# DLRM embedding lookup, pairwise dot products and three-layer top network

A Trainium2 kernel in raw Bass, and a series of changes to it. Each change is traced through the code, then its result is given.

The kernel runs four tiles of 128 samples, with one hand-written program per engine and semaphores as the only ordering between them. GPSIMD gathers 22 embedding vectors per sample into `vecs`; the four `HOT` tables are instead looked up once, by matmuls of one-hot matrices with three bf16 parts of each table. The tensor engine transposes the vectors in six `UNITS` through two `ps_t` banks, and the vector and scalar engines copy even and odd units into `xT`. Dot products of four samples at a time go through `ps_g` into `gram`, where partition 32g + m of chunk c holds the product of vectors m and 4c + g. `layer1` multiplies `gram` by pair weights `w1p` and `denseT` by `w1d`, and two more layers produce one output per sample.

## The inputs

The reference program's inputs, by name, type and shape:

~~~text
r_dense_proj: float32 [512, 128]
ids: int32 [512, 26]
tbl_0: float32 [1000, 128]
tbl_1: float32 [1250, 128]
tbl_2: float32 [125000, 128]
tbl_3: float32 [12500, 128]
tbl_4: float32 [1250, 128]
tbl_5: float32 [1250, 128]
tbl_6: float32 [1250, 128]
tbl_7: float32 [1250, 128]
tbl_8: float32 [1250, 128]
tbl_9: float32 [1000, 128]
tbl_10: float32 [1250, 128]
tbl_11: float32 [12500, 128]
tbl_12: float32 [1000, 128]
tbl_13: float32 [1250, 128]
tbl_14: float32 [12500, 128]
tbl_15: float32 [12500, 128]
tbl_16: float32 [1000, 128]
tbl_17: float32 [1000, 128]
tbl_18: float32 [12500, 128]
tbl_19: float32 [1000, 128]
tbl_20: float32 [12500, 128]
tbl_21: float32 [12500, 128]
tbl_22: float32 [1000, 128]
tbl_23: float32 [12500, 128]
tbl_24: float32 [1250, 128]
tbl_25: float32 [1000, 128]
W_top1: float32 [607, 512]
b_top1: float32 [512]
W_top2: float32 [512, 256]
b_top2: float32 [256]
W_top3: float32 [256, 1]
~~~

## The kernel

This version passes the check below.

~~~python
import concourse.bass as bass
from concourse import mybir
from contextlib import ExitStack
def dlrm_tower(nc, dense, ids, ids_t, tables, w1, b1, w2, b2, w3, y_out):
    fp32 = mybir.dt.float32
    bf16 = mybir.dt.bfloat16
    int32 = mybir.dt.int32
    ALU = mybir.AluOpType
    ACT = mybir.ActivationFunctionType
    P = 128
    B, D = dense.shape
    F = len(tables)
    NV = F + 1
    H1, H2 = w2.shape
    TILES = B // P
    OC1, OC2 = H1 // P, H2 // P
    PAIRS = NV * (NV - 1) // 2
    HOT = [17, 20, 23, 26]
    HOT_STEP = HOT[1] - HOT[0]
    ROWS = tables[HOT[0] - 1].shape[0]
    PC = 8
    RP = ROWS // PC
    assert all(tables[v - 1].shape[0] == ROWS for v in HOT) and RP * PC == ROWS and RP <= P and ROWS < 2 ** 15
    ORDER = [v for v in range(F, -1, -1) if v not in HOT]
    UNITS = [ORDER[i:i + 4] for i in range(0, len(ORDER), 4)]
    NU = len(UNITS)
    HEAD_UNITS = 4
    PAIR_UNITS = 2
    HEAD_AFTER = [[0], [1, 2], [3]] + [[] for _ in HOT[3:]]
    assert NU % PAIR_UNITS == 0
    def pair_columns(i):
        vs = [v for k in range(PAIR_UNITS * i, PAIR_UNITS * (i + 1)) for v in UNITS[k] if v > 0]
        return slice(min(vs) - 1, max(vs))
    SLOTS = 32
    QUAD = P // SLOTS
    CH = -(-NV // QUAD)
    SPAN = 128
    RQ = 1024 // SPAN
    FILLS = P // QUAD // RQ
    FILLED = FILLS // 2
    DVE_SAMPLES, ACT_SAMPLES = (0, 1), (2, 3)
    def pair_row(n, m):
        return D + n * NV - n * (n + 1) // 2 + m - n - 1
    ids_v = ids.rearrange("(t p) f -> t p f", p=P)
    dense_v = dense.rearrange("(t p) d -> t p d", p=P)
    ctx = ExitStack()
    with ctx:
        def sb(name, shape, dt=fp32):
            return ctx.enter_context(nc.sbuf_tensor(name, shape, dt))
        def pb(name, shape):
            return ctx.enter_context(nc.psum_tensor(name, shape, fp32))
        def sem(name):
            return ctx.enter_context(nc.semaphore(name))
        ident = sb("ident", [P, P])
        idx = sb("idx", [P, F], int32)
        vecs = sb("vecs", [P, NV, D])
        xT = sb("xT", [P, P, SLOTS])
        denseT = sb("denseT", [P, P])
        gram = sb("gram", [P, CH, P])
        w1p = sb("w1p", [P, CH, H1])
        w1d = sb("w1d", [P, 2, H1])
        w2s = sb("w2s", [P, OC1, H2])
        w3s = sb("w3s", [P, OC2])
        b1s = sb("b1s", [P, OC1])
        b2s = sb("b2s", [P, OC2])
        h1 = sb("h1", [P, OC1, P])
        h2 = sb("h2", [P, OC2, P])
        y_row = sb("y_row", [1, B])
        hot_ids = sb("hot_ids", [P, len(HOT), B], int32)
        hot_ids16 = sb("hot_ids16", [P, len(HOT), B], mybir.dt.int16)
        hot_table = sb("hot_table", [RP, len(HOT), PC, D])
        row_int = sb("row_int", [P, PC], int32)
        row_no = sb("row_no", [P, PC])
        hot_part = sb("hot_part", [RP, len(HOT), 3, PC, D], bf16)
        hot_left = sb("hot_left", [RP, 2, PC, D])
        one_hot = sb("one_hot", [RP, len(HOT), PC, B], bf16)
        zero = sb("zero", [P, 1])
        hotT = sb("hotT", [P, B, len(HOT)])
        ps_t = [pb(f"ps_t{i}", [P, 4, P]) for i in range(2)]
        ps_g = [pb(f"ps_g{i}", [P, RQ, SPAN]) for i in range(2)]
        ps_m = [pb(f"ps_m{i}", [P, 4, P]) for i in range(2)]
        ps_h1 = [ps_m[o // 2][:, o % 2, :] for o in range(OC1)]
        ps_h2 = [ps_g[o][:, 0, :] for o in range(OC2)]
        ps_y = ps_m[0][0:1, 2, :]
        ps_hot = [ps_g[j // 2][:, j % 2 * 4:j % 2 * 4 + 4, :].rearrange("p a b -> p (a b)") for j in range(len(HOT))]
        w1p_zeroed = sem("w1p_zeroed")
        xT_zeroed = sem("xT_zeroed")
        ident_zero = sem("ident_zero")
        ident_ready = sem("ident_ready")
        rows_counted = sem("rows_counted")
        row_no_ready = sem("row_no_ready")
        hot_ids16_ready = sem("hot_ids16_ready")
        idx_in = [sem(f"idx_in{i}") for i in range(NU // PAIR_UNITS)]
        dense_in = sem("dense_in")
        gathers_begun = sem("gathers_begun")
        gathered = [sem(f"gathered{k}") for k in range(NU)]
        hot_ids_in = [sem(f"hot_ids_in{j}") for j in range(len(HOT))]
        hot_table_in = [sem(f"hot_table_in{j}") for j in range(len(HOT))]
        part_hi = sem("part_hi")
        part_left = sem("part_left")
        part_mid = sem("part_mid")
        part_lo = sem("part_lo")
        zero_ready = sem("zero_ready")
        one_hot_ready = sem("one_hot_ready")
        hot_sums = sem("hot_sums")
        hot_moved = sem("hot_moved")
        hot_placed = sem("hot_placed")
        w1d_in = sem("w1d_in")
        w1d_added = sem("w1d_added")
        denseT_ready = sem("denseT_ready")
        w1p_in = sem("w1p_in")
        w2_in = sem("w2_in")
        bias_in = sem("bias_in")
        transposed = sem("transposed")
        xT_dve = sem("xT_dve")
        xT_act = sem("xT_act")
        dots = [sem(f"dots{r}") for r in range(2)]
        gram_dve = [sem(f"gram_dve{r}") for r in range(2)]
        gram_act = [sem(f"gram_act{r}") for r in range(2)]
        h1_sums = [sem(f"h1_sums{i}") for i in range(2)]
        h1_dve = sem("h1_dve")
        h1_act = sem("h1_act")
        h2_sums = [sem(f"h2_sums{o}") for o in range(2)]
        h2_dve = sem("h2_dve")
        h2_act = sem("h2_act")
        y_sums = sem("y_sums")
        y_copied = sem("y_copied")
        y_stored = sem("y_stored")
        def evacuate_unit(copy, k):
            vs = UNITS[k]
            a = 0
            while a < len(vs):
                e = a + 1
                while e < len(vs) and vs[e] == vs[e - 1] - 1:
                    e += 1
                lo = len(vs) - e
                src = ps_t[k % 2][:, lo:lo + e - a, :].rearrange("p v b -> p b v")
                last = copy(xT[:, :, vs[e - 1]:vs[a] + 1], src)
                a = e
            return last
        def evacuate_gram(copy, i, samples):
            for s in samples:
                own = ps_g[i % 2][SLOTS * s:SLOTS * (s + 1), :, 0:QUAD * QUAD * CH]
                own = own.rearrange("p q (s c g) -> p s g c q", s=QUAD, g=QUAD)[:, s]
                for g in range(QUAD):
                    dst = gram[SLOTS * g:SLOTS * (g + 1), :, i * RQ * QUAD:(i + 1) * RQ * QUAD]
                    dst = dst.rearrange("p c (q s) -> p s c q", s=QUAD)[:, s]
                    last = copy(dst, own[:, g])
            return last
        def wait(eng, signal, value):
            if not isinstance(value, int) or value > 0:
                eng.wait_ge(signal, value)
        block = ctx.enter_context(nc.Block())
        @block.sync
        def _(sp):
            def load_idx(t, i):
                cols = pair_columns(i)
                sp.dma_start(idx[:, cols], ids_v[t][:, cols]).then_inc(idx_in[i], 16)
            def load_dense(t):
                sp.dma_start(vecs[:, 0, :], dense_v[t]).then_inc(dense_in, 16)
            load_idx(0, 0)
            for j, v in enumerate(HOT):
                sp.dma_start(hot_ids[:, j, :], ids_t[v - 1:v, :].to_broadcast([P, B])).then_inc(hot_ids_in[j], 16)
                sp.dma_start(hot_table[:, j, :, :], tables[v - 1].rearrange("(p c) d -> p c d", c=PC)
                             ).then_inc(hot_table_in[j], 16)
                if j == 0:
                    for i in range(1, NU // PAIR_UNITS):
                        load_idx(0, i)
            load_dense(0)
            sp.dma_start(w1d[:, 0, :], w1[0:D, :]).then_inc(w1d_in, 16)
            sp.dma_start(w1d[:, 1, :], w1[D + PAIRS:D + PAIRS + D, :]).then_inc(w1d_in, 16)
            with nc.allow_non_contiguous_dma(reason="biases and the last layer, once, under 2 KB each"):
                sp.dma_start(b1s[:, :], b1.rearrange("(c p) -> p c", p=P)).then_inc(bias_in, 16)
                sp.dma_start(b2s[:, :], b2.rearrange("(c p) -> p c", p=P)).then_inc(bias_in, 16)
                sp.dma_start(w2s[:, :, :], w2.rearrange("(c p) n -> p c n", p=P)).then_inc(w2_in, 16)
                sp.dma_start(w3s[:, :], w3.rearrange("(c p) o -> p (c o)", p=P)).then_inc(w2_in, 16)
            sp.wait_ge(w1p_zeroed, 1)
            for n in range(F):
                p0 = SLOTS * (n % QUAD) + n + 1
                sp.dma_start(w1p[p0:p0 + F - n, n // QUAD, :],
                             w1[pair_row(n, n + 1):pair_row(n, F) + 1, :]).then_inc(w1p_in, 16)
            for t in range(1, TILES):
                for i in range(NU // PAIR_UNITS):
                    sp.wait_ge(transposed, NU * (t - 1) + PAIR_UNITS * (i + 1))
                    load_idx(t, i)
                load_dense(t)
            sp.wait_ge(y_copied, TILES)
            sp.dma_start(y_out.rearrange("b o -> o b"), y_row[:, :]).then_inc(y_stored, 16)
            sp.wait_ge(y_stored, 16)
        @block.gpsimd
        def _(pool):
            nc.gpsimd.memset(ident[:], 0.0).then_inc(ident_zero, 1)
            nc.gpsimd.iota(row_int[:], pattern=[[1, PC]], base=0, channel_multiplier=PC).then_inc(rows_counted, 1)
            pool.wait_ge(ident_zero, 1)
            nc.gpsimd.affine_select(out=ident[:], in_=ident[:], compare_op=ALU.not_equal, fill=1.0, base=0,
                                    pattern=[[-1, P]], channel_multiplier=1).then_inc(ident_ready, 1)
            def gather_tile(t):
                for k in range(NU):
                    if k % PAIR_UNITS == 0:
                        pool.wait_ge(idx_in[k // PAIR_UNITS], 16 * (t + 1))
                        pool.sem_inc(gathers_begun, 1)
                    for v in UNITS[k]:
                        if v > 0:
                            nc.gpsimd.indirect_dma_start(
                                vecs[:, v, :], None, tables[v - 1],
                                bass.IndirectOffsetOnAxis(ap=idx[:, v - 1:v].bitcast(mybir.dt.uint32), axis=0),
                            ).then_inc(gathered[k], 16)
            gather_tile(0)
            with pool.Fori(1, TILES) as t:
                gather_tile(t)
        @block.tensor
        def _(pe):
            xT_moved = [xT_dve, xT_act]
            def look_up(j):
                pe.wait_ge(one_hot_ready, j + 1)
                for i, part_ready in enumerate((part_hi, part_mid, part_lo)):
                    pe.wait_ge(part_ready, j + 1)
                    for c in range(PC):
                        last = nc.tensor.matmul(ps_hot[j], hot_part[:, j, i, c, :], one_hot[:, j, c, :],
                                                start=(i == 0 and c == 0), stop=(i == 2 and c == PC - 1))
                last.then_inc(hot_sums, 1)
            def transpose_unit(t, k):
                pe.wait_ge(gathered[k], 16 * len([v for v in UNITS[k] if v > 0]) * (t + 1))
                if 0 in UNITS[k]:
                    pe.wait_ge(dense_in, 16 * (t + 1))
                wait(pe, xT_moved[k % 2], (NU // 2) * t + k // 2)
                for i, v in enumerate(reversed(UNITS[k])):
                    last = nc.tensor.matmul(ps_t[k % 2][:, i, :], vecs[:, v, :], ident[:], start=True, stop=True,
                                            is_transpose=True)
                last.then_inc(transposed, 1)
            def dot_products(t):
                pe.wait_ge(xT_dve, (NU // 2) * (t + 1))
                pe.wait_ge(xT_act, (NU // 2) * (t + 1))
                pe.wait_ge(hot_placed, t + 1)
                for i in range(FILLS):
                    wait(pe, gram_dve[i % 2], FILLED * t + i // 2)
                    wait(pe, gram_act[i % 2], FILLED * t + i // 2)
                    for q in range(RQ):
                        b = (i * RQ + q) * QUAD
                        m = xT[:, b:b + QUAD, :].rearrange("p b s -> p (b s)")
                        n = xT[:, b:b + QUAD, 0:CH * QUAD]
                        last = nc.tensor.matmul(ps_g[i % 2][:, q, 0:QUAD * QUAD * CH], m, n, start=True, stop=True)
                    last.then_inc(dots[i % 2], 1)
            def h1_add(w, x, start=False, stop=False):
                for o in range(OC1):
                    last = nc.tensor.matmul(ps_h1[o], w[:, o * P:(o + 1) * P], x, start=start and o % 2 == 0,
                                            stop=stop and o % 2 == 1, skip_group_check=True)
                    if stop and o % 2 == 1:
                        last.then_inc(h1_sums[o // 2], 1)
            def layer1(t):
                pe.wait_ge(w1d_added, 1)
                wait(pe, y_copied, t)
                pe.wait_ge(denseT_ready, t + 1)
                h1_add(w1d[:, 0, :], denseT[:], start=True)
                pe.wait_ge(w1p_in, 16 * F)
                for r in range(2):
                    pe.wait_ge(gram_dve[r], FILLED * (t + 1))
                    pe.wait_ge(gram_act[r], FILLED * (t + 1))
                for c in range(CH):
                    h1_add(w1p[:, c, :], gram[:, c, :], stop=(c == CH - 1))
            def layer2(t):
                pe.wait_ge(w2_in, 32)
                for c in range(OC1):
                    pe.wait_ge(h1_dve if c < 2 else h1_act, 2 * t + c % 2 + 1)
                    if c < 3:
                        for o in range(OC2):
                            nc.tensor.matmul(ps_h2[o], w2s[:, c, o * P:(o + 1) * P], h1[:, c, :],
                                             start=(c == 0), stop=False)
                    else:
                        for o in range(OC2):
                            nc.tensor.matmul(ps_h2[o], w2s[:, c, o * P:(o + 1) * P], h1[:, c, :], start=False,
                                             stop=True).then_inc(h2_sums[o], 1)
            def layer3(t):
                for c in range(OC2):
                    pe.wait_ge(h2_dve if c == 0 else h2_act, t + 1)
                    last = nc.tensor.matmul(ps_y, w3s[:, c:c + 1], h2[:, c, :], start=(c == 0), stop=(c == OC2 - 1))
                last.then_inc(y_sums, 1)
            def tile(t, then_next):
                for k in range(HEAD_UNITS, NU):
                    transpose_unit(t, k)
                dot_products(t)
                if then_next:
                    transpose_unit(t + 1, 0)
                    transpose_unit(t + 1, 1)
                layer1(t)
                if then_next:
                    transpose_unit(t + 1, 2)
                layer2(t)
                if then_next:
                    transpose_unit(t + 1, 3)
                layer3(t)
            pe.wait_ge(ident_ready, 1)
            for j in range(len(HOT)):
                look_up(j)
                for k in HEAD_AFTER[j]:
                    transpose_unit(0, k)
            tile(0, True)
            with pe.Fori(1, TILES - 1) as t:
                tile(t, True)
            tile(TILES - 1, False)
        @block.vector
        def _(dve):
            copy = nc.vector.tensor_copy
            def build_one_hot(j):
                dve.wait_ge(hot_ids_in[j], 16)
                copy(hot_ids16[:, j, :], hot_ids[:, j, :]).then_inc(hot_ids16_ready, 1)
                dve.wait_ge(hot_ids16_ready, j + 1)
                for c in range(PC):
                    last = nc.vector.tensor_scalar(one_hot[:, j, c, :], hot_ids16[0:RP, j, :], row_no[0:RP, c:c + 1],
                                                   None, ALU.is_equal)
                last.then_inc(one_hot_ready, 1)
            def take_hi(j):
                dve.wait_ge(part_hi, j + 1)
                nc.vector.tensor_tensor(hot_left[:, j % 2], hot_table[:, j], hot_part[:, j, 0],
                                        ALU.subtract).then_inc(part_left, 1)
            def take_mid(j):
                dve.wait_ge(part_mid, j + 1)
                nc.vector.tensor_tensor(hot_part[:, j, 2], hot_left[:, j % 2], hot_part[:, j, 1],
                                        ALU.subtract).then_inc(part_lo, 1)
            def move_units(t, first, end):
                for k in range(first, end):
                    if k % 2 == 0:
                        dve.wait_ge(transposed, NU * t + k + 1)
                        evacuate_unit(copy, k).then_inc(xT_dve, 1)
            def move_gram(t):
                for i in range(FILLS):
                    dve.wait_ge(dots[i % 2], FILLED * t + i // 2 + 1)
                    evacuate_gram(copy, i, DVE_SAMPLES).then_inc(gram_dve[i % 2], 1)
            def tile(t, then_next):
                move_units(t, HEAD_UNITS, NU)
                move_gram(t)
                if then_next:
                    move_units(t + 1, 0, 2)
                dve.wait_ge(h1_sums[0], t + 1)
                for o in range(2):
                    nc.vector.tensor_scalar(h1[:, o, :], ps_h1[o], b1s[:, o:o + 1], 0.0, ALU.add,
                                            ALU.max).then_inc(h1_dve, 1)
                if then_next:
                    move_units(t + 1, 2, 3)
                dve.wait_ge(h2_sums[0], t + 1)
                nc.vector.tensor_scalar(h2[:, 0, :], ps_h2[0], b2s[:, 0:1], 0.0, ALU.add, ALU.max).then_inc(h2_dve, 1)
                if then_next:
                    move_units(t + 1, 3, HEAD_UNITS)
                dve.wait_ge(y_sums, t + 1)
                copy(y_row[:, bass.ts(t, P)], ps_y).then_inc(y_copied, 1)
            nc.vector.memset(zero[:], 0.0).then_inc(zero_ready, 1)
            nc.vector.memset(xT[:, :, NV:SLOTS], 0.0).then_inc(xT_zeroed, 1)
            dve.wait_ge(rows_counted, 1)
            copy(row_no[:], row_int[:]).then_inc(row_no_ready, 1)
            dve.wait_ge(row_no_ready, 1)
            build_one_hot(0)
            take_hi(0)
            for j in range(len(HOT)):
                if j + 1 < len(HOT):
                    build_one_hot(j + 1)
                take_mid(j)
                if j + 1 < len(HOT):
                    take_hi(j + 1)
                if j > 0:
                    for k in HEAD_AFTER[j - 1]:
                        move_units(0, k, k + 1)
            dve.wait_ge(w1d_in, 32)
            nc.vector.tensor_tensor(w1d[:, 0, :], w1d[:, 0, :], w1d[:, 1, :], ALU.add).then_inc(w1d_added, 1)
            dve.wait_ge(bias_in, 32)
            tile(0, True)
            with dve.Fori(1, TILES - 1) as t:
                tile(t, True)
            tile(TILES - 1, False)
        @block.scalar
        def _(act):
            copy = nc.scalar.copy
            def place_hot(t):
                copy(xT[:, :, HOT[0]:HOT[-1] + 1:HOT_STEP], hotT[:, bass.ts(t, P), :]).then_inc(hot_placed, 1)
            def move_units(t, first, end):
                for k in range(first, end):
                    if k % 2 == 1:
                        act.wait_ge(transposed, NU * t + k + 1)
                        evacuate_unit(copy, k).then_inc(xT_act, 1)
                        if k == NU - 1:
                            copy(denseT[:], ps_t[k % 2][:, 0, :]).then_inc(denseT_ready, 1)
            def move_gram(t):
                for i in range(FILLS):
                    act.wait_ge(dots[i % 2], FILLED * t + i // 2 + 1)
                    evacuate_gram(copy, i, ACT_SAMPLES).then_inc(gram_act[i % 2], 1)
            def tile(t, then_next):
                move_units(t, HEAD_UNITS, NU)
                move_gram(t)
                if then_next:
                    move_units(t + 1, 0, 2)
                act.wait_ge(h1_sums[1], t + 1)
                for o in range(2, OC1):
                    nc.scalar.activation(h1[:, o, :], ps_h1[o], ACT.Relu, bias=b1s[:, o:o + 1]).then_inc(h1_act, 1)
                if then_next:
                    move_units(t + 1, 2, 3)
                act.wait_ge(h2_sums[1], t + 1)
                nc.scalar.activation(h2[:, 1, :], ps_h2[1], ACT.Relu, bias=b2s[:, 1:2]).then_inc(h2_act, 1)
                if then_next:
                    move_units(t + 1, 3, HEAD_UNITS)
                    place_hot(t + 1)
            def round_hi(j):
                act.wait_ge(hot_table_in[j], 16)
                copy(hot_part[:, j, 0], hot_table[:, j]).then_inc(part_hi, 1)
            def round_mid(j):
                act.wait_ge(part_left, j + 1)
                copy(hot_part[:, j, 1], hot_left[:, j % 2]).then_inc(part_mid, 1)
            act.wait_ge(zero_ready, 1)
            copy(w1p[:], zero[:].unsqueeze(2).to_broadcast([P, CH, H1])).then_inc(w1p_zeroed, 1)
            round_hi(0)
            round_mid(0)
            round_hi(1)
            act.wait_ge(xT_zeroed, 1)
            for j in range(len(HOT)):
                if j + 1 < len(HOT):
                    round_mid(j + 1)
                if j + 2 < len(HOT):
                    round_hi(j + 2)
                act.wait_ge(hot_sums, j + 1)
                copy(hotT[:, :, j], ps_hot[j]).then_inc(hot_moved, 1)
                for k in HEAD_AFTER[j]:
                    move_units(0, k, k + 1)
            act.wait_ge(hot_moved, len(HOT))
            place_hot(0)
            act.wait_ge(bias_in, 32)
            tile(0, True)
            with act.Fori(1, TILES - 1) as t:
                tile(t, True)
            tile(TILES - 1, False)
def kernel(**inputs):
    import numpy as np
    import concourse.bacc as bacc
    from concourse.bass_utils import run_bass_kernel_spmd
    nc = bacc.Bacc("TRN2", target_bir_lowering=False, num_devices=1)
    fields = inputs["ids"].shape[1]
    names = ["r_dense_proj", "ids"] + [f"tbl_{i}" for i in range(fields)]
    names += ["W_top1", "b_top1", "W_top2", "b_top2", "W_top3"]
    arrays, aps = {}, {}
    for name in names:
        a = np.ascontiguousarray(inputs[name])
        arrays[f"in_{name}"] = a
        aps[name] = nc.dram_tensor(f"in_{name}", a.shape, mybir.dt.from_np(a.dtype), kind="ExternalInput").ap()
    arrays["in_ids_t"] = np.ascontiguousarray(np.asarray(inputs["ids"]).T)
    ids_t = nc.dram_tensor("in_ids_t", arrays["in_ids_t"].shape, mybir.dt.from_np(arrays["in_ids_t"].dtype),
                           kind="ExternalInput").ap()
    batch = inputs["ids"].shape[0]
    y = nc.dram_tensor("y", (batch, 1), mybir.dt.float32, kind="ExternalOutput").ap()
    dlrm_tower(nc, aps["r_dense_proj"], aps["ids"], ids_t, [aps[f"tbl_{i}"] for i in range(fields)],
               aps["W_top1"], aps["b_top1"], aps["W_top2"], aps["b_top2"], aps["W_top3"], y)
    result = run_bass_kernel_spmd(nc, [arrays], core_ids=[0])
    return result.results[0]["y"]
~~~

## The check

Each version is built for the chip and then run in the instruction-level simulator with its race detector on. The run must end, and the outputs must be finite and agree with the reference within bounds. A version can fail by a data race (a PSUM bank conflict among them), a semaphore race, a deadlock, NaN or inf, wrong values, a read of memory that it has not written, or a refusal by the build. The simulator fills memory that was never written with NaN and refuses most reads of bytes that still belong to an earlier tile.

## Change 1, to the kernel above

~~~diff
--- before.py
+++ after.py
@@ -34,11 +34,17 @@
     SLOTS = 32
     QUAD = P // SLOTS
     CH = -(-NV // QUAD)
+    PACKED = (CH + 1) // 2
     SPAN = 128
     RQ = 1024 // SPAN
     FILLS = P // QUAD // RQ
     FILLED = FILLS // 2
     DVE_SAMPLES, ACT_SAMPLES = (0, 1), (2, 3)
+    def moved(c):
+        return CH - c, QUAD * c + 1, NV - QUAD * c - 1
+    for c in range(PACKED, CH):
+        into, row, rows = moved(c)
+        assert 0 < into < PACKED and rows <= QUAD * into + 1
     def pair_row(n, m):
         return D + n * NV - n * (n + 1) // 2 + m - n - 1
     ids_v = ids.rearrange("(t p) f -> t p f", p=P)
@@ -57,7 +63,7 @@
         xT = sb("xT", [P, P, SLOTS])
         denseT = sb("denseT", [P, P])
         gram = sb("gram", [P, CH, P])
-        w1p = sb("w1p", [P, CH, H1])
+        w1p = sb("w1p", [P, PACKED, H1])
         w1d = sb("w1d", [P, 2, H1])
         w2s = sb("w2s", [P, OC1, H2])
         w3s = sb("w3s", [P, OC2])
@@ -117,6 +123,7 @@
         dots = [sem(f"dots{r}") for r in range(2)]
         gram_dve = [sem(f"gram_dve{r}") for r in range(2)]
         gram_act = [sem(f"gram_act{r}") for r in range(2)]
+        packed = sem("packed")
         h1_sums = [sem(f"h1_sums{i}") for i in range(2)]
         h1_dve = sem("h1_dve")
         h1_act = sem("h1_act")
@@ -176,14 +183,29 @@
                 sp.dma_start(w3s[:, :], w3.rearrange("(c p) o -> p (c o)", p=P)).then_inc(w2_in, 16)
             sp.wait_ge(w1p_zeroed, 1)
             for n in range(F):
-                p0 = SLOTS * (n % QUAD) + n + 1
-                sp.dma_start(w1p[p0:p0 + F - n, n // QUAD, :],
+                c, p0 = n // QUAD, n + 1
+                if c >= PACKED:
+                    into, row, _ = moved(c)
+                    c, p0 = into, p0 - row
+                p0 += SLOTS * (n % QUAD)
+                sp.dma_start(w1p[p0:p0 + F - n, c, :],
                              w1[pair_row(n, n + 1):pair_row(n, F) + 1, :]).then_inc(w1p_in, 16)
+            def pack(t):
+                for r in range(2):
+                    sp.wait_ge(gram_dve[r], FILLED * (t + 1))
+                    sp.wait_ge(gram_act[r], FILLED * (t + 1))
+                for c in range(PACKED, CH):
+                    into, row, rows = moved(c)
+                    for g in range(0, P, SLOTS):
+                        sp.dma_start(gram[g:g + rows, into, :], gram[g + row:g + row + rows, c, :]
+                                     ).then_inc(packed, 16)
             for t in range(1, TILES):
                 for i in range(NU // PAIR_UNITS):
                     sp.wait_ge(transposed, NU * (t - 1) + PAIR_UNITS * (i + 1))
                     load_idx(t, i)
                 load_dense(t)
+                pack(t - 1)
+            pack(TILES - 1)
             sp.wait_ge(y_copied, TILES)
             sp.dma_start(y_out.rearrange("b o -> o b"), y_row[:, :]).then_inc(y_stored, 16)
             sp.wait_ge(y_stored, 16)
@@ -256,8 +278,10 @@
                 for r in range(2):
                     pe.wait_ge(gram_dve[r], FILLED * (t + 1))
                     pe.wait_ge(gram_act[r], FILLED * (t + 1))
-                for c in range(CH):
-                    h1_add(w1p[:, c, :], gram[:, c, :], stop=(c == CH - 1))
+                for c in range(PACKED):
+                    if c == 1:
+                        pe.wait_ge(packed, 16 * QUAD * (CH - PACKED) * (t + 1))
+                    h1_add(w1p[:, c, :], gram[:, c, :], stop=(c == PACKED - 1))
             def layer2(t):
                 pe.wait_ge(w2_in, 32)
                 for c in range(OC1):
@@ -404,7 +428,7 @@
                 act.wait_ge(part_left, j + 1)
                 copy(hot_part[:, j, 1], hot_left[:, j % 2]).then_inc(part_mid, 1)
             act.wait_ge(zero_ready, 1)
-            copy(w1p[:], zero[:].unsqueeze(2).to_broadcast([P, CH, H1])).then_inc(w1p_zeroed, 1)
+            copy(w1p[:], zero[:].unsqueeze(2).to_broadcast([P, PACKED, H1])).then_inc(w1p_zeroed, 1)
             round_hi(0)
             round_mid(0)
             round_hi(1)
~~~

The change folds the upper chunks of `gram` into unused rows of lower ones by DMAs in `pack`, and shrinks `w1p` to `PACKED` chunks with its rows placed to match. Two things are to be checked: whether `pack`'s copies are ordered by `packed` against `layer1` and the next tile's `evacuate_gram`, and whether the rows from `moved` pair each dot product with its own `w1p` weight.

`pack(t)` waits for `gram_dve` and `gram_act` at 2(t + 1), so all four fills are in `gram`. It then issues 3 × 4 DMAs of 16, or 192 on `packed`, from chunks 4 to 6 into chunks 1 to 3. The loads before it on the sync engine wait for nothing later than tile t's transposes, which come before those fills. Tile t + 1's DMAs need fills that the tensor engine starts after `layer1(t)`, so `packed` at 192(t + 1) is tile t's full count, which the Trainium skill ("DMA: Bandwidth & Descriptors") equates with landed data. `layer1` waits for it before chunk 1; chunk 0 is no destination.

The next `evacuate_gram` waits on `dots` from later matmuls, and matmuls complete in program order (the Trainium skill, "TensorE: Matmul & The Clock Gate"). It therefore follows the copies and `layer1`'s reads.

`moved` gives (3, 17, 10), (2, 21, 6) and (1, 25, 2) for chunks 4, 5 and 6. The product of m and n = 4c + g lands on row 32g + m - `row`; the weights of n start, with m = n + 1, at `n + 1 - row` in the same quadrant, so each pair meets its weight. The overwritten rows have m ≤ 4·`into` ≤ n, which carried zero weights. Unused rows keep zeros from `w1p_zeroed`.

Verdict: it passes the check.

Result: the version passed the check.

## Change 2, to the kernel above

~~~diff
--- before.py
+++ after.py
@@ -21,9 +21,12 @@
     PC = 8
     RP = ROWS // PC
     assert all(tables[v - 1].shape[0] == ROWS for v in HOT) and RP * PC == ROWS and RP <= P and ROWS < 2 ** 15
-    ORDER = [v for v in range(F, -1, -1) if v not in HOT]
-    UNITS = [ORDER[i:i + 4] for i in range(0, len(ORDER), 4)]
+    LATE = [3, 2, 1]
+    EARLY = [v for v in range(F, 0, -1) if v not in HOT + LATE] + [0]
+    UNITS = [EARLY[i:i + 4] for i in range(0, len(EARLY), 4)] + [LATE]
     NU = len(UNITS)
+    DENSE_UNIT = NU - 2
+    assert DENSE_UNIT % 2 == 0 and 0 in UNITS[DENSE_UNIT]
     HEAD_UNITS = 4
     PAIR_UNITS = 2
     HEAD_AFTER = [[0], [1, 2], [3]] + [[] for _ in HOT[3:]]
@@ -34,6 +37,7 @@
     SLOTS = 32
     QUAD = P // SLOTS
     CH = -(-NV // QUAD)
+    assert max(LATE) < QUAD
     SPAN = 128
     RQ = 1024 // SPAN
     FILLS = P // QUAD // RQ
~~~

The change regroups the transposed vectors so that 3, 2 and 1 form the last unit and vector 0 closes the unit before it, named `DENSE_UNIT`. Two things are to be checked: whether `evacuate_unit` pairs each run of the new `UNITS` with its slots in `ps_t`, and whether the scalar engine's copy into `denseT` reads the `ps_t` slot that holds vector 0.

`EARLY` has 20 entries, so `UNITS` is five units of four followed by `[3, 2, 1]`. Unit 4 is `[6, 5, 4, 0]`, and `transpose_unit` writes `reversed(UNITS[k])`, so slots 0 to 3 of `ps_t[0]` hold vectors 0, 4, 5, 6. `evacuate_unit` finds the run 6, 5, 4 with `lo` = 1 and copies slots 1 to 3 to `xT` columns 4 to 6. The run 0 has `lo` = 0 and takes slot 0. Unit 5 is one run with `lo` = 0, from slots 0 to 2 to columns 1 to 3. Every vector reaches its own column.

`denseT` is written under `if k == NU - 1:`, which is k = 5, from `ps_t[k % 2][:, 0, :]`, which is slot 0 of `ps_t[1]`. That slot holds vector 1, the first of 1, 2, 3. Vector 0 was in `ps_t[0]`. `DENSE_UNIT` appears only in its definition and its assertion and steers no copy.

`layer1` therefore multiplies `w1d`, the summed weights of the dense input, by the first table's embedding. Every sample's hidden sums are wrong, and so is `y_out`.

Verdict: it gives wrong values.

Result: the version gave wrong values.

~~~text
output 0 (512, 1): relative error 9.141e-01 (under 2e-2 is asked for); farthest at (233, 0): 0.033853910863399506 for 0.8291754722595215
~~~

## Change 3, to the kernel above

~~~diff
--- before.py
+++ after.py
@@ -114,6 +114,7 @@
         transposed = sem("transposed")
         xT_dve = sem("xT_dve")
         xT_act = sem("xT_act")
+        xT_late = sem("xT_late")
         dots = [sem(f"dots{r}") for r in range(2)]
         gram_dve = [sem(f"gram_dve{r}") for r in range(2)]
         gram_act = [sem(f"gram_act{r}") for r in range(2)]
@@ -126,8 +127,8 @@
         y_sums = sem("y_sums")
         y_copied = sem("y_copied")
         y_stored = sem("y_stored")
-        def evacuate_unit(copy, k):
-            vs = UNITS[k]
+        def evacuate_unit(copy, k, samples=slice(0, P)):
+            vs = sorted(UNITS[k])
             a = 0
             while a < len(vs):
                 e = a + 1
~~~

The change allocates a semaphore `xT_late`, gives `evacuate_unit` a `samples` parameter with a default, and makes it walk each unit's vectors in ascending order. Two things are to be checked: whether all `P` samples of each vector reach `xT` before `xT_dve` or `xT_act` is raised, and whether `lo` selects the `ps_t` slot into which `transpose_unit` wrote the vector being copied.

`samples` is never read in the body of `evacuate_unit`, and the destination is still `xT[:, :, vs[e - 1]:vs[a] + 1]`, all 128 samples. The loop test `vs[e] == vs[e - 1] - 1` is never true on an ascending list, so each vector gets a copy of its own, four in a full unit. Only the last carries the increment, and the Trainium skill ("PSUM — Partial Sum Buffer") calls both engines' queues strict FIFO. This place holds, and `xT_late` is used by nothing.

`transpose_unit` writes `reversed(UNITS[k])`, so slot i holds the i-th smallest vector. With e = a + 1, `lo = len(vs) - e` is `len(vs) - 1 - a`, while the destination column is `vs[a]`, whose slot is a. In unit 0, slots 0 to 3 hold 21, 22, 24, 25, and column 21 receives vector 25, 22 receives 24, 24 receives 22 and 25 receives 21. In unit 5, columns 0 and 2 are exchanged.

Column 17 is filled by `place_hot` and stays right, so the weight for pair (0, 17) in `w1p` multiplies the product of vectors 2 and 17. Pairs across units meet wrong weights in `layer1`, and the output is wrong.

Verdict: it gives wrong values.

Result: the version gave wrong values.

~~~text
output 0 (512, 1): relative error 3.611e-01 (under 2e-2 is asked for); farthest at (157, 0): -0.004343703389167786 for 0.3016323447227478
~~~
